# A change to a kernel

A Trainium2 kernel in raw Bass. Each change is traced through the code before it is run; then its result is given, and at the end why.

## The inputs

From the reference program:

~~~python
kernel_name = 'mk_vit_tower_d2_tok_img1024_r4_897436'
~~~

The reference program's inputs, by name, type and shape:

~~~text
x: float32 [32, 3, 96, 96]
L0_tok_W_lin: float32 [256, 768]
L0_tok_b_lin: float32 [256]
L0_tok_class_token: float32 [1, 1, 256]
L0_tok_position_embeddings: float32 [1, 37, 256]
L0_attn_cond_in_W: float32 [256, 128]
L0_attn_rot_theta: float32 [64]
L0_attn_cond_norm_w: float32 [128]
L0_attn_delta_W: float32 [128, 784]
L0_attn_qkv_ramp_logit: float32 [3, 256]
L0_attn_beta_ramp_logit: float32 [16]
L0_attn_ctrl_W: float32 [256, 1056]
L0_attn_ctrl_b: float32 [1056]
L0_attn_q_conv_w: float32 [256, 4]
L0_attn_k_conv_w: float32 [256, 4]
L0_attn_v_conv_w: float32 [256, 4]
L0_attn_out_norm_w: float32 [16]
L0_attn_out_proj_W: float32 [256, 256]
L0_attn_out_proj_b: float32 [256]
L0_ffn_w1: float32 [1024, 256]
L0_ffn_conv_w: float32 [1024, 1, 3]
L0_ffn_conv_b: float32 [1024]
L0_ffn_w2: float32 [256, 1024]
L1_attn_Wq: float32 [16, 16, 256]
L1_attn_bq: float32 [16, 16]
L1_attn_Wk: float32 [16, 16, 256]
L1_attn_bk: float32 [16, 16]
L1_attn_Wv: float32 [16, 16, 256]
L1_attn_bv: float32 [16, 16]
L1_ffn_gate_w: float32 [32, 256]
L1_ffn_gate_bias: float32 [32]
L1_ffn_w_gate: float32 [32, 128, 256]
L1_ffn_w_up: float32 [32, 128, 256]
L1_ffn_w_down: float32 [32, 256, 128]
L1_ffn_sh_gate: float32 [256, 256]
L1_ffn_sh_up: float32 [256, 256]
L1_ffn_sh_down: float32 [256, 256]
~~~

## The kernel

This version passes the check below. Parts that the changes do not touch are left out, as marked.

~~~python
from contextlib import ExitStack
import numpy as np
import concourse.bass as bass
from concourse import mybir
F32, F16, BF16 = mybir.dt.float32, mybir.dt.float16, mybir.dt.bfloat16
ALU = mybir.AluOpType
ACT = mybir.ActivationFunctionType
AX = mybir.AxisListType.X
B, S, D, H = 32, 37, 256, 16
DH = D // H
T = B * S
NP = S - 1
FK = 3 * 16 * 16 // 128
NCH = 4
BC = B // NCH
CH = BC * S
HG, HJ = 4, 4
BW = 128
HID = 1024
FC = HID // 128
NE, NX = 32, 34
NT = (T + 127) // 128
TP = NT * 128
LAST = T - (NT - 1) * 128
BP = B // 2
HALF = T // 2
HT = (HALF + 127) // 128
LEAD = 6
MAGIC = 12582912.0
NEG = -1.0e30
WS = 256.0
AS = 16.0
TWO_PI_HI, TWO_PI_LO = 6.28125, 0.0019353071795864769
SMALL = {}
# ... lines 35 to 39 left out
NSMALL = _at
EVENTS = (
# ... lines 42 to 47 left out
    + [f"ln{i}_{k}" for i in range(1, 5) for k in ("sq", "rec", "xh", "xl")]
    + ["states", "csq", "crec", "chh", "chl", "dbh", "dbl"]
    + ["conv", "post", "qksq", "qkrec", "kqh", "kql", "vh", "vl"]
    + ["decay", "km", "u", "later", "added", "prodq", "o", "qcol", "qadded", "ocopy", "oread",
       "osq", "oms", "ors", "on", "ogh", "ogl"]
    + ["wsum", "wq", "xabs", "am1", "mx1_tok", "xq", "fy", "fconv", "sil", "fabs", "am2", "mx2_tok", "scaled", "hq", "taps"]
    + ["pad1", "qk1h", "qk1l", "v1h", "km1", "psub", "pexp", "pth"]
    + ["combine", "shared_one", "whi", "wsc", "wlo", "gu", "silu", "t1", "a", "ah", "al", "dn", "res"]
)
def plan_tiles():
    place, count = {}, {"act": 0, "dve": 0, "oq": 0}
    def add(key, who):
        count[who] += 1
        place[key] = (len(place), who, count[who])
    def norm(name):
        for q in range(NCH):
            add((name, "m", q), "dve")
        add((name, "v"), "act")
        for q in range(NCH):
            add((name, "r", q), "dve")
# ... lines 68 to 96 left out
                add(("A", j, c, n), "act")
        for n in range(7):
            add(("AT", j, n), "dve")
    for g in range(1, len(GROUPS)):
        place[("W", g)] = (len(place), "sub", GROUPS[g][0])
    for g in QGROUPS:
        add(("oq", g), "oq")
    add(("ws",), "dve")
# ... lines 105 to 109 left out
    def token_max(name):
        for n in range(3):
            add((name, "t", n), "dve")
        for n in range(3):
            add((name, "r", n), "act")
        for n in range(3):
            add((name, "m", n), "act")
# ... lines 117 to 149 left out
        add(("hR", n), "act")
    return place
GROUPS = [(t, min(t + 8, S)) for t in range(0, S, 8)]
QGROUPS = [4]
OPARTS = [0, 32, S]
QROWS = GROUPS[QGROUPS[0]][0]
RING, QRING, QLAG = 6, 4, 3
FORDER = [("f1", 0)] + [x for f in range(1, FC, 2) for x in
                        [("f1", f)] + ([("f1", f + 1)] if f + 1 < FC else []) + [("fc", f)]]
SCALED = (2, 4, 6)
SSPLIT = [3, 3, 3, 3, 3, 1]
PROBE = {"s1": ("op", 1, NCH - 1), "s2": ("f2", 1, NCH - 1), "s3": ("OT", 7)}
ASPLIT = [6, 6, 5, 5, 5, 5]
ASTART = [sum(ASPLIT[:i]) for i in range(len(ASPLIT))]
def tower(nc, a, out, probe=None):
    place = plan_tiles()
    order = list(place)
    with ExitStack() as ctx:
        def sb(name, shape, dt=F32):
            return ctx.enter_context(nc.sbuf_tensor(name, shape, dt))
        def sem(name):
            return ctx.enter_context(nc.semaphore(name))
        ev = {name: sem(name) for name in EVENTS}
        own = {e: sem("own_" + e) for e in ("act", "dve", "pool")}
        filled = {"act": sem("filled_act"), "dve": sem("filled_dve")}
        emptied = {"act": sem("emptied_act"), "dve": sem("emptied_dve"), "sub": ev["u"], "oq": ev["oread"]}
        psum = ctx.enter_context(nc.psum_tensor("psum", [128, 8, 512], F32))
        banks = [psum[:, i] for i in range(8)]
        def bank(key):
            return banks[place[key][0] % 8]
        def who(key):
            return place[key][1]
        def nth(key):
            return place[key][2]
        def full(eng, key):
            eng.wait_ge(filled[who(key)], nth(key))
        hT = sb("hT", [128, 2, T])
        xh = sb("xh", [128, 2, TP], F16)
        xl = sb("xl", [128, 2, TP], F16)
        ident = sb("ident", [128, 128])
# ... lines 190 to 198 left out
        ARENA = 44800
        arena = sb("arena", [128, ARENA])
        def carve(at, *shape, dt=F32, parts=128):
            n = int(np.prod(shape))
            words = n if dt == F32 else (n + 1) // 2
            assert at + words <= ARENA, (at, words)
            v = arena[0:parts, at:at + words]
            if dt != F32:
                v = v.bitcast(dt)
            names = "abcde"[:len(shape)]
            return v.rearrange(f"p ({' '.join(names)}) -> p {' '.join(names)}",
                               **{k: s for k, s in zip(names[1:], shape[1:])}) if len(shape) > 1 else v
        def sm(name, i=0, rows=slice(0, 128)):
            return small[rows, SMALL[name][0] + i:SMALL[name][0] + i + 1]
        def after(eng, key):
            eng.wait_ge(emptied[who(key)], nth(key))
        def cols(q, n=CH):
            return slice(q * n, (q + 1) * n)
        def seq(v):
            return v.rearrange("p (b s) -> p b s", s=S)
# ... lines 219 to 224 left out
        LN_AT = 34100
# ... lines 226 to 265 left out
        vl = carve(39264, 2, T, dt=F16)
        gb = carve(40448, 2, HJ, S)
        AB = carve(19100, HJ, 2, S, S)
        bvt = carve(11840, S, HJ, DH)
        ASB = carve(0, 2, S, 128, parts=74)
        KM = carve(30052, 2, B, 2, S, dt=F16)
        KML = carve(9472, 2, B, 2, S, dt=F16)
        ring = carve(0, RING, 512)
        inner = carve(3072, 7 * HJ * DH)
        qring = carve(8064, QRING, 320)
        prodq = carve(3968, 2, HJ * DH * QROWS)
        o = carve(9472, S, HJ, DH)
        osq = carve(30052, S, HJ, DH)
        oms = carve(15008, 2, S * HJ)
        gate = carve(40744, 2, T)
# ... lines 281 to 283 left out
        w1raw = carve(33340, 2, HID)
        w2raw = carve(35388, FC, D)
# ... lines 286 to 295 left out
        wsum = carve(18948, 4)
        wabs = carve(30052, 2048)
# ... lines 298 to 311 left out
        P_ = carve(14528, 2, BP, HG, 64)
# ... lines 313 to 319 left out
        WH = carve(0, NX // 2, 2, 3, D, dt=F16)
        WL = carve(13056, NX // 2, 2, 3, D, dt=F16)
# ... lines 322 to 324 left out
        t1 = carve(30016, HALF)
# ... lines 326 to 328 left out
        LG = 34352
# ... lines 330 to 348 left out
        comb_dram = nc.dram_tensor("comb", [NX // 2, 2, 2, HALF], F32).ap()
        def added_by(s_, g):
            return sum(len(GROUPS) - 1 - x // 8 for x in range(s_)) + g - s_ // 8
        def q_columns(s_):
            return [g for g in QGROUPS if s_ < GROUPS[g][1]]
        def column(eng, dst, kind, s_, t0, t1):
            w = t1 - t0
            a_ = AB[:, :, kind, t0:t1, s_].rearrange("p j t -> p t j").unsqueeze(3).to_broadcast([128, w, HJ, DH])
            u = bvt[:, s_].unsqueeze(1).to_broadcast([128, w, HJ, DH])
            return eng.tensor_tensor(dst[:, 0:w * HJ * DH].rearrange("p (t j v) -> p t j v", j=HJ, v=DH), a_, u,
                                     ALU.mult)
        block = ctx.enter_context(nc.Block())
        GATE_UP, ACC = 3, 0
        out_rows = out.rearrange("b s d -> (b s) d")
        def half_tiles(hf):
            return [(i, hf * HALF + 128 * i, min(128, HALF - 128 * i)) for i in range(HT)]
        def moe_sp(sp):
            def weights(i, s_):
                sp.dma_start(wraw[:, s_], a["wmoe"][i, s_]).then_inc(ev[f"wraw{s_}"], 16)
            def combine(hf, i, s_):
                sp.dma_start(cb_[:, s_], comb_dram[i, s_, hf:hf + 1].partition_broadcast(128)).then_inc(
                    ev[f"comb{s_}"], 16)
# ... lines 371 to 379 left out
            for hf in range(2):
                base = NX * hf
                for s_ in range(2):
                    if hf:
                        sp.wait_ge(ev["t1"], base - 1 + s_)
                    combine(hf, 0, s_)
                if hf == 0:
                    with sp.Fori(0, (NX - LEAD - 2) // 2) as i:
                        for s_ in range(2):
                            sp.wait_ge(ev["t1"], i * 2 + (s_ + 1))
                            combine(hf, i + 1, s_)
                            sp.wait_ge(ev["wlo"], i * 2 + (s_ + LEAD + 1))
# ... lines 392 to 409 left out
            def low(i, s_):
                return pool.tensor_tensor(WL[:, i, s_], wraw[:, s_], WH[:, i, s_], ALU.subtract)
# ... lines 412 to 419 left out
            def high(i, s_, count):
                act.wait_ge(ev[f"wraw{s_}"], count)
                act.activation(WH[:, i, s_], wraw[:, s_], ACT.Copy, scale=WS).then_inc(ev["whi"], 1)
                act.activation(wraw[:, s_], wraw[:, s_], ACT.Copy, scale=WS).then_inc(ev["wsc"], 1)
# ... lines 424 to 445 left out
            def turn(e2, s_, first, loop):
                act.wait_ge(ev["gu"], e2 + (s_ + 1))
                if not first or s_:
                    act.wait_ge(ev["a"], e2 + s_)
                act.activation(sg.rearrange("p (c t) -> p c t", c=2), psum[:, GATE_UP:GATE_UP + 2, 0:CH], ACT.Silu,
                               scale=1.0 / WS).then_inc(ev["silu"], 1)
                if not first:
                    act.wait_ge(ev["dn"], e2 + (s_ - 1))
                act.wait_ge(ev["a"], e2 + (s_ + 1))
                act.activation(ah[:, s_], t1, ACT.Copy).then_inc(ev["ah"], 1)
# ... lines 456 to 578 left out
            def down(hf, i, s_, e2, start=False, stop=False):
                pe.wait_ge(ev["al"], e2 + (s_ + 1))
                for t, _, m in half_tiles(0):
                    dst = psum[0:m, ACC + t // 2, (t % 2) * D:(t % 2) * D + D]
                    lo, hi = al[:, s_, 128 * t:128 * t + m], ah[:, s_, 128 * t:128 * t + m]
                    pe.matmul(dst, hi, WH[:, i, s_, 2], start=start and t % 2 == 0, stop=False, skip_group_check=True)
                    pe.matmul(dst, hi, WL[:, i, s_, 2], start=False, stop=False, skip_group_check=True)
                    ins = pe.matmul(dst, lo, WH[:, i, s_, 2], start=False, stop=stop, skip_group_check=True)
                ins.then_inc(ev["dn"], 1)
# ... lines 588 to 602 left out
            def load(dst, src, name):
                sp.dma_start(dst, src).then_inc(ev[name], 16)
# ... lines 605 to 631 left out
        def _(pool):
            chain = [0]
            def link(ins, hold=True):
                chain[0] += 1
                ins.then_inc(own["pool"], 1)
                if hold:
                    pool.wait_ge(own["pool"], chain[0])
            link(pool.memset(ident[:], 1.0))
            link(pool.affine_select(out=ident[:], in_=ident[:], pattern=[[-1, 128]], compare_op=ALU.is_equal, fill=0.0,
                                 base=0, channel_multiplier=1))
            link(pool.tensor_copy(identh[:], ident[:]))
            link(pool.memset(mean_ones[:], 1.0 / D))
            link(pool.memset(spread[:], 1.0 / 32))
            link(pool.memset(hm[:], 1.0))
            link(pool.affine_select(out=hm[:], in_=hm[:], pattern=[[-16, 8]], compare_op=ALU.is_ge, fill=0.0, base=0,
# ... lines 647 to 682 left out
            for j in range(HJ):
                bt = gb[:, 1, j, :].unsqueeze(2).to_broadcast([128, S, S])
                pool.tensor_tensor(AB[:, j, 0], dq[:, j], bt, ALU.mult).then_inc(ev["decay"], 1)
                pool.wait_ge(ev["decay"], j + 1)
            after(pool, ("AT", HJ - 1, 6))
            m = 0
            for s_ in range(S):
                if s_:
                    pool.wait_ge(ev["u"], s_)
                if s_ < QROWS:
                    if s_ >= 2:
                        pool.wait_ge(ev["o"], s_ - 1)
                    w = s_ + 1
                    dst = prodq[:, s_ % 2, 0:HJ * DH * w].rearrange("p (s j v) -> p s j v", j=HJ, v=DH)
                    aq = AB[:, :, 1, s_, 0:w].rearrange("p j s -> p s j").unsqueeze(3).to_broadcast([128, w, HJ, DH])
                    pool.tensor_tensor(dst, aq, bvt[:, 0:w], ALU.mult).then_inc(
                        ev["prodq"], 1)
                for g in q_columns(s_):
                    if m >= QRING:
                        pool.wait_ge(ev["qadded"], m - QRING + 1)
                    column(pool, qring[:, m % QRING], 1, s_, max(s_, GROUPS[g][0]), GROUPS[g][1]).then_inc(
                        ev["qcol"], 1)
                    m += 1
            after(pool, ("op", 1, NCH - 1))
            for i in range(FC // 2):
                for k in range(3):
# ... lines 709 to 724 left out
        def _(act):
            chain = [0]
            def link(ins, hold=True):
                chain[0] += 1
                ins.then_inc(own["act"], 1)
                if hold:
                    act.wait_ge(own["act"], chain[0])
            def norm(name, split=True):
                for q in range(NCH):
                    after(act, (name, "m", q))
                    act.activation(sq[:, :, cols(q)], xc[:, :, cols(q)], ACT.Square).then_inc(ev[name + "_sq"], 1)
                full(act, (name, "v"))
                act.activation(sd, bank((name, "v"))[:, 0:CH], ACT.Sqrt, bias=eps[:, 0:1]).then_inc(emptied["act"], 1)
                for q in range(NCH):
                    after(act, (name, "r", q))
                    if split:
                        act.activation(xh[:, :, cols(q)], xc[:, :, cols(q)], ACT.Copy).then_inc(ev[name + "_xh"], 1)
            act.wait_ge(ev["l_wlin"], 16)
            act.activation(wlinh, wlin, ACT.Copy).then_inc(ev["wlinh"], 1)
            for q in range(NCH):
                act.wait_ge(ev[f"l_x{q}"], 16)
# ... lines 746 to 782 left out
            def through_silu(m):
                act.wait_ge(ev["conv"], m + 1)
                act.activation(post[:, m], acc[:, m % 2], ACT.Silu).then_inc(ev["post"], 1)
                act.wait_ge(ev["post"], m + 1)
                if m < 4:
                    act.activation(squares[:, m], post[:, m], ACT.Square).then_inc(ev["qksq"], 1)
                else:
                    act.activation(vh[:, m - 4], post[:, m], ACT.Copy).then_inc(ev["vh"], 1)
            act.wait_ge(ev["ln1_xl"], NCH)
            for m in range(6):
# ... lines 793 to 809 left out
            for m in range(4):
                after(act, ("n2r", m, NCH - 1))
                act.activation(kqh[:, m % 2, :, 1 - m // 2, :], seq(post[:, m]), ACT.Copy).then_inc(ev["kqh"], 1)
            for j in range(HJ):
                if j == 0:
# ... lines 815 to 818 left out
                for c in range(2):
                    for n in range(len(ASPLIT)):
                        full(act, ("A", j, c, n))
                        b0, nb = ASTART[n], ASPLIT[n]
                        src = bank(("A", j, c, n))[0:74, 0:nb * 74].rearrange("p (b g s) -> p g b s", b=nb, g=2)
                        dst = ASB[:, j % 2].rearrange("p s (g b) -> p g b s", g=HG)[:, 2 * c:2 * c + 2, b0:b0 + nb, :]
                        act.activation(dst, src, ACT.Copy).then_inc(emptied["act"], 1)
            for i, w in ((0, w1raw), (1, w2raw)):
                act.wait_ge(ev["l_w1"], 32)
                act.activation(wabs, w.rearrange("p a b -> p (a b)"), ACT.Abs,
                                        accum_out=wsum[:, i:i + 1]).then_inc(ev["wsum"], 1)
                act.wait_ge(ev["wsum"], i + 1)
            act.wait_ge(ev["o"], QROWS)
            act.activation(osq[:, 0:QROWS], o[:, 0:QROWS], ACT.Square).then_inc(ev["osq"], 1)
            for i, g in enumerate(QGROUPS):
                t0, t1 = GROUPS[g]
                act.wait_ge(ev["qadded"], sum(len(q_columns(x)) for x in range(t1)) - (len(q_columns(t1 - 1)) - 1))
                src = bank(("oq", g))[:, 0:64 * (t1 - t0)].rearrange("p (t j v) -> p t j v", j=HJ, v=DH)
                act.activation(o[:, t0:t1], src, ACT.Copy).then_inc(ev["ocopy"], 1)
                act.activation(osq[:, t0:t1], src, ACT.Square).then_inc(ev["oread"], 1)
            for i in range(2):
                act.wait_ge(ev["oms"], i + 1)
                act.activation(oms[:, 1, OPARTS[i] * HJ:OPARTS[i + 1] * HJ], oms[:, 0, OPARTS[i] * HJ:OPARTS[i + 1] * HJ],
                               ACT.Sqrt, scale=1.0 / DH, bias=eps[:, 1:2]).then_inc(ev["ors"], 1)
            after(act, ("oT", 9))
            for q in range(NCH):
                act.activation(ogh[:, :, cols(q)], og[:, :, cols(q)], ACT.Copy).then_inc(ev["ogh"], 1)
            def token_max(name):
                for kind, dst in (("r", rcb), ("m", mxb)):
                    for n in range(3):
                        w = min(512, T - 512 * n)
                        full(act, (name, kind, n))
                        act.activation(dst[:, 512 * n:512 * n + w], bank((name, kind, n))[:, 0:w], ACT.Copy).then_inc(emptied["act"], 1)
            norm("ln2", split=False)
            act.activation(sq, xc, ACT.Abs).then_inc(ev["xabs"], 1)
            token_max("mx1")
            for f in range(0, FC, 2):
# ... lines 856 to 907 left out
        def _(dve):
            chain = [0]
            def link(ins, hold=True):
                chain[0] += 1
                ins.then_inc(own["dve"], 1)
                if hold:
                    dve.wait_ge(own["dve"], chain[0])
# ... lines 915 to 936 left out
            def low_images(q):
                dve.wait_ge(ev["xth"], q + 1)
                dve.tensor_tensor(xtl[:, :, cols(q, n)], xraw[:, :, cols(q, n)], xth[:, :, cols(q, n)],
                                           ALU.subtract).then_inc(ev["xtl"], 1)
                dve.wait_ge(ev["xtl"], q + 1)
# ... lines 942 to 958 left out
            def tok_evac(q):
                for c in range(2):
                    full(dve, ("tok", c, q))
                    pc = small[:, pos0 + c * S + 1:pos0 + (c + 1) * S]
                    dve.tensor_tensor(seq(hT[:, c])[:, q * BC:(q + 1) * BC, 1:S],
                                              bank(("tok", c, q))[:, 0:n].rearrange("p (b s) -> p b s", s=NP),
                                              pc.unsqueeze(1).to_broadcast([128, BC, NP]), ALU.add).then_inc(emptied["dve"], 1)
                    after(dve, ("tok", c, q))
# ... lines 967 to 988 left out
            def by_pos(x):
                return x.unsqueeze(1).to_broadcast([128, B, S])
# ... lines 991 to 1035 left out
            def low_qk(m):
                dve.wait_ge(ev["kqh"], m + 1)
                kq = 1 - m // 2
                dve.tensor_tensor(kql[:, m % 2, :, kq, :], seq(post[:, m]), kqh[:, m % 2, :, kq, :],
                                           ALU.subtract).then_inc(ev["kql"], 1)
# ... lines 1041 to 1051 left out
            for n_ in range(5):
# ... lines 1053 to 1055 left out
                dve.tensor_tensor(bvt[:, t0:t0 + nt], bank(("vT", n_))[:, 0:nt * 64].rearrange(
                    "p (t j v) -> p t j v", j=HJ, v=DH), beta, ALU.mult).then_inc(emptied["dve"], 1)
                after(dve, ("vT", n_))
            def mask_keys(j):
                if j:
                    full(dve, ("A", j - 1, 1, len(ASPLIT) - 1))
                for c in range(2):
                    for g_ in range(2):
# ... lines 1064 to 1066 left out
                        if c and g_:
                            ins.then_inc(ev["km"], 1)
                            dve.wait_ge(ev["km"], j + 1)
                        else:
                            link(ins, hold=False)
            dve.wait_ge(ev["vl"], 2)
            mask_keys(0)
            for j in range(HJ):
                if j + 1 < HJ:
                    mask_keys(j + 1)
                for n_ in range(7):
                    s0, ns = 6 * n_, min(6, S - 6 * n_)
                    full(dve, ("AT", j, n_))
                    dve.wait_ge(ev["decay"], j + 1)
                    dst = AB[:, j, :, :, s0:s0 + ns].rearrange("p i t s -> p s i t")
                    dve.tensor_tensor(dst, bank(("AT", j, n_))[:, 0:ns * 74].rearrange(
# ... lines 1083 to 1085 left out
            def reduce_o(t):
                dve.wait_ge(ev["prodq"], t + 1)
                w = t + 1
                dve.tensor_reduce(o[:, t], prodq[:, t % 2, 0:HJ * DH * w].rearrange(
                    "p (s j v) -> p j v s", j=HJ, v=DH), AX, ALU.add).then_inc(ev["o"], 1)
            n_ = 0
            for g, (g0, g1) in enumerate(GROUPS):
                if g:
                    dve.wait_ge(ev["added"], added_by(g0 - 1, g))
                    rows = bvt[:, g0:g1].rearrange("p t j v -> p (t j v)")
                    dve.tensor_tensor(rows, rows, bank(("W", g))[:, 0:64 * (g1 - g0)], ALU.subtract).then_inc(ev["u"], 1)
                for s_ in range(g0, g1):
                    if s_:
                        dve.wait_ge(ev["u"], s_)
                    inside = s_ + 1 < g1
                    if inside:
                        link(column(dve, inner, 0, s_, s_ + 1, g1), hold=False)
                        inner_done = chain[0]
                    for g2 in range(g + 1, len(GROUPS)):
                        if n_ >= RING:
                            dve.wait_ge(ev["added"], n_ - RING + 1)
                        column(dve, ring[:, n_ % RING], 0, s_, *GROUPS[g2]).then_inc(ev["later"], 1)
                        n_ += 1
                        if inside and g2 == g + 1:
                            break
                    if inside:
                        dve.wait_ge(own["dve"], inner_done)
                        rows = bvt[:, s_ + 1:g1].rearrange("p t j v -> p (t j v)")
                        dve.tensor_tensor(rows, rows, inner[:, 0:64 * (g1 - s_ - 1)], ALU.subtract).then_inc(ev["u"], 1)
                        for g2 in range(g + 2, len(GROUPS)):
                            if n_ >= RING:
                                dve.wait_ge(ev["added"], n_ - RING + 1)
                            column(dve, ring[:, n_ % RING], 0, s_, *GROUPS[g2]).then_inc(ev["later"], 1)
                            n_ += 1
                    if 1 <= s_ <= QROWS:
                        reduce_o(s_ - 1)
            def quantise():
                full(dve, ("ws",))
                dve.tensor_scalar(wsum[:, 2:4], bank(("ws",))[:, 0:2], 1.0 / HID, 1e-5, ALU.mult, ALU.max).then_inc(emptied["dve"], 1)
                after(dve, ("ws",))
                link(dve.reciprocal(wsum[:, 0:2], wsum[:, 2:4]))
                for i, (w, wq) in enumerate(((w1raw, w1q), (w2raw, w2q))):
                    flat = w.rearrange("p a b -> p (a b)")
                    link(dve.tensor_scalar(flat, flat, wsum[:, i:i + 1], MAGIC, ALU.mult, ALU.add))
                    link(dve.tensor_scalar(flat, flat, -MAGIC, 1.0, ALU.add, ALU.min))
                    dve.tensor_scalar(wq.rearrange("p a b -> p (a b)"), flat, -1.0, None, ALU.max).then_inc(ev["wq"], 1)
                    dve.wait_ge(ev["wq"], i + 1)
            for i in range(2):
                ts = slice(OPARTS[i], OPARTS[i + 1])
                tj = slice(OPARTS[i] * HJ, OPARTS[i + 1] * HJ)
                dve.wait_ge(ev["osq"], 1)
                if i:
                    dve.wait_ge(ev["oread"], len(QGROUPS))
                dve.tensor_reduce(oms[:, 0, tj].rearrange("p (t j) -> p t j", j=HJ), osq[:, ts], AX, ALU.add).then_inc(
                    ev["oms"], 1)
            for i in range(2):
# ... lines 1142 to 1145 left out
                if i:
                    dve.wait_ge(ev["ocopy"], len(QGROUPS))
                dve.tensor_tensor(o[:, ts], o[:, ts], oms[:, 0, tj].rearrange("p (t j) -> p t j", j=HJ).unsqueeze(
                    3).to_broadcast([128, OPARTS[i + 1] - OPARTS[i], HJ, DH]), ALU.mult).then_inc(ev["on"], 1)
                dve.wait_ge(ev["on"], i + 1)
            quantise()
            for n_ in range(10):
# ... lines 1153 to 1201 left out
            def largest(f):
                dve.wait_ge(ev["fabs"], f + 1)
                dve.tensor_tensor(am, fab[:, 0] if f == 0 else am, fab[:, f % 2], ALU.max).then_inc(ev["am2"], 1)
                dve.wait_ge(ev["am2"], f + 1)
# ... lines 1206 to 1262 left out
            def mask1(j):
                if j:
                    dve.wait_ge(filled["dve"], nth(("S", j - 1, len(SSPLIT) - 1)))
                for c in range(2):
                    for g_ in range(2):
                        one = hm[:, 4 * g_ + j:4 * g_ + j + 1]
                        link(dve.tensor_scalar(km1[:, c, :, g_, :], seq(k1h[:, c]), one, None, ALU.mult), hold=False)
                        dve.tensor_scalar(km1l[:, c, :, g_, :], seq(k1l[:, c]), one, None, ALU.mult).then_inc(ev["km1"], 1)
# ... lines 1271 to 1275 left out
                    dve.tensor_tensor(x, bank(("S", j, n))[0:101, 0:148 * k].rearrange("p (x s) -> p x s", s=S),
                                              causal[0:101].unsqueeze(1).to_broadcast([101, 4 * k, S]), ALU.add).then_inc(emptied["dve"], 1)
# ... lines 1278 to 1325 left out
        def _(pe):
            def fill(key):
                n = place[key][0]
                if n >= 8:
                    after(pe, order[n - 8])
                return banks[n % 8]
            def product(dst, wh, wl, mh, ml, start, stop):
                pe.matmul(dst, wh, mh, start=start, stop=False)
                pe.matmul(dst, wh, ml, start=False, stop=False)
                return pe.matmul(dst, wl, mh, start=False, stop=stop)
# ... lines 1336 to 1395 left out
            def control(ps, w, wd, q):
                for k in range(2):
                    product(ps, ctrlh[:, k, w], ctrll[:, k, w], xh[:, k, cols(q)], xl[:, k, cols(q)], k == 0, False)
                return product(ps, dwh[:, wd], dwl[:, wd], chh[:, cols(q)], chl[:, cols(q)], False, True)
# ... lines 1400 to 1430 left out
            for n_ in range(5):
                ps = fill(("vT", n_))
                for t in range(8 * n_, min(8 * n_ + 8, S)):
                    for hg in range(HG):
# ... lines 1435 to 1437 left out
                        ins = pe.matmul(dst, seq(vl[:, hg // 2])[:, :, t], pick, start=False, stop=True)
                ins.then_inc(filled[who(("vT", n_))], 1)
            for j in range(HJ):
                pe.wait_ge(ev["km"], j + 1)
                for c in range(2):
                    for n_, nb in enumerate(ASPLIT):
# ... lines 1444 to 1455 left out
                        ins = pe.transpose(ps[:, 74 * (s_ % 6):74 * (s_ % 6) + 74], ASB[:, j % 2, s_, :],
                                           ident[0:74, 0:74])
                    ins.then_inc(filled[who(("AT", j, n_))], 1)
            n_, m = 0, 0
            for s_ in range(S + QLAG):
                if s_ < S:
                    for g in range(s_ // 8 + 1, len(GROUPS)):
                        bk = fill(("W", g)) if s_ == 0 else bank(("W", g))
                        w = 64 * (GROUPS[g][1] - GROUPS[g][0])
                        pe.wait_ge(ev["later"], n_ + 1)
                        pe.matmul(bk[:, 0:w], ident[:], ring[:, n_ % RING, 0:w], start=s_ == 0,
                                  stop=s_ + 1 == GROUPS[g][0], skip_group_check=True).then_inc(ev["added"], 1)
                        n_ += 1
                x = s_ - QLAG
                for g in q_columns(x) if x >= 0 else []:
                    bk = fill(("oq", g)) if x == 0 else bank(("oq", g))
                    t0, (g0, g1) = max(x, GROUPS[g][0]), GROUPS[g]
                    pe.wait_ge(ev["qcol"], m + 1)
                    pe.matmul(bk[:, 64 * (t0 - g0):64 * (g1 - g0)], ident[:], qring[:, m % QRING, 0:64 * (g1 - t0)],
                              start=x == 0, stop=x + 1 == g1, skip_group_check=True).then_inc(ev["qadded"], 1)
                    m += 1
            pe.wait_ge(ev["wsum"], 2)
            pe.matmul(fill(("ws",))[:, 0:2], mean_ones[:], wsum[:, 0:2], start=True, stop=True).then_inc(filled[who(("ws",))], 1)
            for n_ in range(10):
                if n_ in (0, 8):
                    pe.wait_ge(ev["on"], 1 + n_ // 8)
                ps = fill(("oT", n_))
                for t in range(4 * n_, min(4 * n_ + 4, S)):
                    ins = pe.transpose(ps[0:64, 128 * (t % 4):128 * (t % 4) + 128],
# ... lines 1485 to 1496 left out
            def token_max(name):
# ... lines 1498 to 1504 left out
                for kind, row in (("r", 1), ("m", 3)):
                    for n in range(3):
                        bk = fill((name, kind, n))
                        for i in range(4 * n, min(4 * n + 4, NT)):
                            w = min(128, T - 128 * i)
                            ins = pe.matmul(bk[:, 128 * (i % 4):128 * (i % 4) + w],
                                            mxt[0:w, row, i:i + 1].to_broadcast([w, 128]), ident[0:w, 0:w],
                                            start=True, stop=True)
                        ins.then_inc(filled[who((name, kind, n))], 1)
            norm("ln2", lambda q: ("op", 1, q))
            pe.wait_ge(ev["am1"], 1)
# ... lines 1516 to 1629 left out
def lay_out(i):
# ... lines 1631 to 1656 left out
    def put(name, v):
        s[:v.shape[0], SMALL[name][0]:SMALL[name][1]] = v
# ... lines 1659 to 1676 left out
    put("onw", np.tile(f["L0_attn_out_norm_w"], 128 // DH).reshape(128, 1))
    a["small"] = s
    return a
def kernel(**inputs):
    import concourse.bacc as _bacc
    from concourse.bass_utils import run_bass_kernel_spmd as _run
    nc = _bacc.Bacc("TRN2", target_bir_lowering=False, num_devices=1)
    arrays = {"in_" + n: v for n, v in lay_out(inputs).items()}
    a = {n[3:]: nc.dram_tensor(n, v.shape, mybir.dt.from_np(v.dtype), kind="ExternalInput").ap()
         for n, v in arrays.items()}
    out = nc.dram_tensor("out", (B, S, D), F32, kind="ExternalOutput").ap()
    tower(nc, a, out)
    r = _run(nc, [arrays], core_ids=[0])
    return r.results[0]["out"]
~~~

## The check

Each version is built for the chip and then run in the instruction-level simulator with its race detector on. The run must end, and the outputs must be finite and agree with the reference within bounds. A version can fail by a data race, a semaphore race, a deadlock, NaN or inf, wrong values, a read of memory that it has not written, or a refusal by the build. The simulator fills memory that was never written with NaN and refuses most reads of bytes that still belong to an earlier tile.

## Change 1, to the kernel above

~~~diff
--- before.py
+++ after.py
@@ -48,7 +48,7 @@
     + [f"ln{i}_{k}" for i in range(1, 5) for k in ("sq", "rec", "xh", "xl")]
     + ["states", "csq", "crec", "chh", "chl", "dbh", "dbl"]
     + ["conv", "post", "qksq", "qkrec", "kqh", "kql", "vh", "vl"]
-    + ["decay", "km", "u", "later", "added", "prodq", "o", "qcol", "qadded", "ocopy", "oread",
+    + ["decay", "km", "rload", "u", "bcopy", "ucopy", "later", "added", "prodq", "o", "qcol", "qadded", "ocopy", "oread",
        "osq", "oms", "ors", "on", "ogh", "ogl"]
     + ["wsum", "wq", "xabs", "am1", "mx1_tok", "xq", "fy", "fconv", "sil", "fabs", "am2", "mx2_tok", "scaled", "hq", "taps"]
     + ["pad1", "qk1h", "qk1l", "v1h", "km1", "psub", "pexp", "pth"]
@@ -97,8 +97,8 @@
                 add(("A", j, c, n), "act")
         for n in range(7):
             add(("AT", j, n), "dve")
-    for g in range(1, len(GROUPS)):
-        place[("W", g)] = (len(place), "sub", GROUPS[g][0])
+    for g in range(len(GROUPS)):
+        place[("R", g)] = (len(place), "row", GROUPS[g][1])
     for g in QGROUPS:
         add(("oq", g), "oq")
     add(("ws",), "dve")
@@ -150,10 +150,23 @@
         add(("hR", n), "act")
     return place
 GROUPS = [(t, min(t + 8, S)) for t in range(0, S, 8)]
-QGROUPS = [4]
-OPARTS = [0, 32, S]
+QGROUPS = [3, 4]
 QROWS = GROUPS[QGROUPS[0]][0]
-RING, QRING, QLAG = 6, 4, 3
+OPARTS = [0, QROWS, S]
+QWIDE = 64 * (S - QROWS)
+RING, QRING = 3, 3
+def q_until(s_):
+    if s_ >= 24:
+        return min(s_ + 1, 18 + ((s_ - 23) * 19 + 12) // 13)
+    return max(0, 9 * (s_ - 3) // 10)
+def later_ops(s_):
+    g = s_ // 8 + 1
+    n = len(GROUPS)
+    if g == n:
+        return []
+    return [(g, g + 1), (g + 1, n)] if s_ + 1 == GROUPS[g][0] and g + 1 < n else [(g, n)]
+def finals(s_):
+    return s_ - s_ // 8
 FORDER = [("f1", 0)] + [x for f in range(1, FC, 2) for x in
                         [("f1", f)] + ([("f1", f + 1)] if f + 1 < FC else []) + [("fc", f)]]
 SCALED = (2, 4, 6)
@@ -172,7 +185,7 @@
         ev = {name: sem(name) for name in EVENTS}
         own = {e: sem("own_" + e) for e in ("act", "dve", "pool")}
         filled = {"act": sem("filled_act"), "dve": sem("filled_dve")}
-        emptied = {"act": sem("emptied_act"), "dve": sem("emptied_dve"), "sub": ev["u"], "oq": ev["oread"]}
+        emptied = {"act": sem("emptied_act"), "dve": sem("emptied_dve"), "row": ev["bcopy"], "oq": ev["oread"]}
         psum = ctx.enter_context(nc.psum_tensor("psum", [128, 8, 512], F32))
         banks = [psum[:, i] for i in range(8)]
         def bank(key):
@@ -266,15 +279,17 @@
         vl = carve(39264, 2, T, dt=F16)
         gb = carve(40448, 2, HJ, S)
         AB = carve(19100, HJ, 2, S, S)
-        bvt = carve(11840, S, HJ, DH)
+        bvt = carve(12032, S, HJ, DH)
         ASB = carve(0, 2, S, 128, parts=74)
         KM = carve(30052, 2, B, 2, S, dt=F16)
         KML = carve(9472, 2, B, 2, S, dt=F16)
-        ring = carve(0, RING, 512)
-        inner = carve(3072, 7 * HJ * DH)
-        qring = carve(8064, QRING, 320)
-        prodq = carve(3968, 2, HJ * DH * QROWS)
-        o = carve(9472, S, HJ, DH)
+        ring = carve(0, RING, 64 * (S - 8))
+        prodq = carve(5568, 2, HJ * DH * QROWS)
+        qring = carve(37436, QRING, QWIDE)
+        inner = carve(40260, 7 * HJ * DH)
+        o = carve(9664, S, HJ, DH)
+        ut = carve(15400, HJ, DH, S)
+        negident = carve(44300, 128)
         osq = carve(30052, S, HJ, DH)
         oms = carve(15008, 2, S * HJ)
         gate = carve(40744, 2, T)
@@ -349,12 +364,13 @@
         comb_dram = nc.dram_tensor("comb", [NX // 2, 2, 2, HALF], F32).ap()
         def added_by(s_, g):
             return sum(len(GROUPS) - 1 - x // 8 for x in range(s_)) + g - s_ // 8
-        def q_columns(s_):
-            return [g for g in QGROUPS if s_ < GROUPS[g][1]]
-        def column(eng, dst, kind, s_, t0, t1):
+        def row(s_, n=1):
+            g = s_ // 8
+            return bank(("R", g))[:, 64 * (s_ - 8 * g):64 * (s_ - 8 * g + n)]
+        def column(eng, dst, kind, s_, t0, t1, u):
             w = t1 - t0
             a_ = AB[:, :, kind, t0:t1, s_].rearrange("p j t -> p t j").unsqueeze(3).to_broadcast([128, w, HJ, DH])
-            u = bvt[:, s_].unsqueeze(1).to_broadcast([128, w, HJ, DH])
+            u = u.unsqueeze(1).to_broadcast([128, w, HJ, DH])
             return eng.tensor_tensor(dst[:, 0:w * HJ * DH].rearrange("p (t j v) -> p t j v", j=HJ, v=DH), a_, u,
                                      ALU.mult)
         block = ctx.enter_context(nc.Block())
@@ -640,6 +656,7 @@
             link(pool.affine_select(out=ident[:], in_=ident[:], pattern=[[-1, 128]], compare_op=ALU.is_equal, fill=0.0,
                                  base=0, channel_multiplier=1))
             link(pool.tensor_copy(identh[:], ident[:]))
+            link(pool.tensor_scalar(negident, ident[:], -1.0, None, ALU.mult))
             link(pool.memset(mean_ones[:], 1.0 / D))
             link(pool.memset(spread[:], 1.0 / 32))
             link(pool.memset(hm[:], 1.0))
@@ -685,24 +702,19 @@
                 pool.tensor_tensor(AB[:, j, 0], dq[:, j], bt, ALU.mult).then_inc(ev["decay"], 1)
                 pool.wait_ge(ev["decay"], j + 1)
             after(pool, ("AT", HJ - 1, 6))
-            m = 0
             for s_ in range(S):
-                if s_:
-                    pool.wait_ge(ev["u"], s_)
+                pool.wait_ge(ev["ucopy"], s_ + 1)
                 if s_ < QROWS:
                     if s_ >= 2:
                         pool.wait_ge(ev["o"], s_ - 1)
                     w = s_ + 1
-                    dst = prodq[:, s_ % 2, 0:HJ * DH * w].rearrange("p (s j v) -> p s j v", j=HJ, v=DH)
-                    aq = AB[:, :, 1, s_, 0:w].rearrange("p j s -> p s j").unsqueeze(3).to_broadcast([128, w, HJ, DH])
-                    pool.tensor_tensor(dst, aq, bvt[:, 0:w], ALU.mult).then_inc(
-                        ev["prodq"], 1)
-                for g in q_columns(s_):
-                    if m >= QRING:
-                        pool.wait_ge(ev["qadded"], m - QRING + 1)
-                    column(pool, qring[:, m % QRING], 1, s_, max(s_, GROUPS[g][0]), GROUPS[g][1]).then_inc(
-                        ev["qcol"], 1)
-                    m += 1
+                    dst = prodq[:, s_ % 2, 0:HJ * DH * w].rearrange("p (j v s) -> p j v s", j=HJ, v=DH)
+                    aq = AB[:, :, 1, s_, 0:w].unsqueeze(2).to_broadcast([128, HJ, DH, w])
+                    pool.tensor_tensor(dst, aq, ut[:, :, :, 0:w], ALU.mult).then_inc(ev["prodq"], 1)
+                for x in range(q_until(s_ - 1), q_until(s_)):
+                    if x >= QRING:
+                        pool.wait_ge(ev["qadded"], x - QRING + 1)
+                    column(pool, qring[:, x % QRING], 1, x, max(x, QROWS), S, bvt[:, x]).then_inc(ev["qcol"], 1)
             after(pool, ("op", 1, NCH - 1))
             for i in range(FC // 2):
                 for k in range(3):
@@ -823,16 +835,23 @@
                         src = bank(("A", j, c, n))[0:74, 0:nb * 74].rearrange("p (b g s) -> p g b s", b=nb, g=2)
                         dst = ASB[:, j % 2].rearrange("p s (g b) -> p g b s", g=HG)[:, 2 * c:2 * c + 2, b0:b0 + nb, :]
                         act.activation(dst, src, ACT.Copy).then_inc(emptied["act"], 1)
-            for i, w in ((0, w1raw), (1, w2raw)):
-                act.wait_ge(ev["l_w1"], 32)
-                act.activation(wabs, w.rearrange("p a b -> p (a b)"), ACT.Abs,
-                                        accum_out=wsum[:, i:i + 1]).then_inc(ev["wsum"], 1)
-                act.wait_ge(ev["wsum"], i + 1)
-            act.wait_ge(ev["o"], QROWS)
-            act.activation(osq[:, 0:QROWS], o[:, 0:QROWS], ACT.Square).then_inc(ev["osq"], 1)
+            def weight_sums():
+                for i, w in ((0, w1raw), (1, w2raw)):
+                    act.wait_ge(ev["l_w1"], 32)
+                    act.activation(wabs, w.rearrange("p a b -> p (a b)"), ACT.Abs,
+                                   accum_out=wsum[:, i:i + 1]).then_inc(ev["wsum"], 1)
+                    act.wait_ge(ev["wsum"], i + 1)
+            for s_ in range(S):
+                act.wait_ge(ev["bcopy"], s_ + 1)
+                act.activation(ut[:, :, :, s_], bvt[:, s_], ACT.Copy).then_inc(ev["ucopy"], 1)
+                if s_ == 12:
+                    weight_sums()
+                if s_ == QROWS + 4:
+                    act.wait_ge(ev["o"], QROWS)
+                    act.activation(osq[:, 0:QROWS], o[:, 0:QROWS], ACT.Square).then_inc(ev["osq"], 1)
             for i, g in enumerate(QGROUPS):
                 t0, t1 = GROUPS[g]
-                act.wait_ge(ev["qadded"], sum(len(q_columns(x)) for x in range(t1)) - (len(q_columns(t1 - 1)) - 1))
+                act.wait_ge(ev["qadded"], t1)
                 src = bank(("oq", g))[:, 0:64 * (t1 - t0)].rearrange("p (t j v) -> p t j v", j=HJ, v=DH)
                 act.activation(o[:, t0:t1], src, ACT.Copy).then_inc(ev["ocopy"], 1)
                 act.activation(osq[:, t0:t1], src, ACT.Square).then_inc(ev["oread"], 1)
@@ -1086,39 +1105,37 @@
             def reduce_o(t):
                 dve.wait_ge(ev["prodq"], t + 1)
                 w = t + 1
-                dve.tensor_reduce(o[:, t], prodq[:, t % 2, 0:HJ * DH * w].rearrange(
-                    "p (s j v) -> p j v s", j=HJ, v=DH), AX, ALU.add).then_inc(ev["o"], 1)
+                dve.tensor_reduce(o[:, t], prodq[:, t % 2, 0:HJ * DH * w].rearrange("p (j v s) -> p j v s", j=HJ, v=DH),
+                                  AX, ALU.add).then_inc(ev["o"], 1)
+            added_after = [added_by(s_, hi - 1) for s_ in range(S) for _, hi in later_ops(s_)]
             n_ = 0
-            for g, (g0, g1) in enumerate(GROUPS):
-                if g:
-                    dve.wait_ge(ev["added"], added_by(g0 - 1, g))
-                    rows = bvt[:, g0:g1].rearrange("p t j v -> p (t j v)")
-                    dve.tensor_tensor(rows, rows, bank(("W", g))[:, 0:64 * (g1 - g0)], ALU.subtract).then_inc(ev["u"], 1)
-                for s_ in range(g0, g1):
-                    if s_:
-                        dve.wait_ge(ev["u"], s_)
-                    inside = s_ + 1 < g1
-                    if inside:
-                        link(column(dve, inner, 0, s_, s_ + 1, g1), hold=False)
-                        inner_done = chain[0]
-                    for g2 in range(g + 1, len(GROUPS)):
-                        if n_ >= RING:
-                            dve.wait_ge(ev["added"], n_ - RING + 1)
-                        column(dve, ring[:, n_ % RING], 0, s_, *GROUPS[g2]).then_inc(ev["later"], 1)
-                        n_ += 1
-                        if inside and g2 == g + 1:
-                            break
-                    if inside:
-                        dve.wait_ge(own["dve"], inner_done)
-                        rows = bvt[:, s_ + 1:g1].rearrange("p t j v -> p (t j v)")
-                        dve.tensor_tensor(rows, rows, inner[:, 0:64 * (g1 - s_ - 1)], ALU.subtract).then_inc(ev["u"], 1)
-                        for g2 in range(g + 2, len(GROUPS)):
-                            if n_ >= RING:
-                                dve.wait_ge(ev["added"], n_ - RING + 1)
-                            column(dve, ring[:, n_ % RING], 0, s_, *GROUPS[g2]).then_inc(ev["later"], 1)
-                            n_ += 1
-                    if 1 <= s_ <= QROWS:
-                        reduce_o(s_ - 1)
+            for s_ in range(S):
+                g1 = GROUPS[s_ // 8][1]
+                u = row(s_).rearrange("p (j v) -> p j v", j=HJ)
+                inside = s_ + 1 < g1
+                g = s_ // 8
+                if s_ > 8 * g:
+                    dve.wait_ge(ev["u"], finals(s_))
+                elif g:
+                    dve.wait_ge(ev["added"], added_by(s_ - 1, g))
+                else:
+                    dve.wait_ge(ev["rload"], len(GROUPS))
+                dve.tensor_copy(bvt[:, s_], u).then_inc(ev["bcopy"], 1)
+                if inside:
+                    link(column(dve, inner, 0, s_, s_ + 1, g1, u), hold=False)
+                    inner_done = chain[0]
+                    if 2 <= s_ < QROWS + 2:
+                        reduce_o(s_ - 2)
+                    dve.wait_ge(own["dve"], inner_done)
+                    rest = row(s_ + 1, g1 - s_ - 1)
+                    dve.tensor_tensor(rest, rest, inner[:, 0:64 * (g1 - s_ - 1)], ALU.subtract).then_inc(ev["u"], 1)
+                for lo, hi in later_ops(s_):
+                    if n_ >= RING:
+                        dve.wait_ge(ev["added"], added_after[n_ - RING])
+                    column(dve, ring[:, n_ % RING], 0, s_, GROUPS[lo][0], GROUPS[hi - 1][1], u).then_inc(ev["later"], 1)
+                    n_ += 1
+                if not inside and 2 <= s_ < QROWS + 2:
+                    reduce_o(s_ - 2)
             def quantise():
                 full(dve, ("ws",))
                 dve.tensor_scalar(wsum[:, 2:4], bank(("ws",))[:, 0:2], 1.0 / HID, 1e-5, ALU.mult, ALU.max).then_inc(emptied["dve"], 1)
@@ -1456,29 +1473,37 @@
                         ins = pe.transpose(ps[:, 74 * (s_ % 6):74 * (s_ % 6) + 74], ASB[:, j % 2, s_, :],
                                            ident[0:74, 0:74])
                     ins.then_inc(filled[who(("AT", j, n_))], 1)
-            n_, m = 0, 0
-            for s_ in range(S + QLAG):
-                if s_ < S:
-                    for g in range(s_ // 8 + 1, len(GROUPS)):
-                        bk = fill(("W", g)) if s_ == 0 else bank(("W", g))
-                        w = 64 * (GROUPS[g][1] - GROUPS[g][0])
-                        pe.wait_ge(ev["later"], n_ + 1)
-                        pe.matmul(bk[:, 0:w], ident[:], ring[:, n_ % RING, 0:w], start=s_ == 0,
-                                  stop=s_ + 1 == GROUPS[g][0], skip_group_check=True).then_inc(ev["added"], 1)
-                        n_ += 1
-                x = s_ - QLAG
-                for g in q_columns(x) if x >= 0 else []:
-                    bk = fill(("oq", g)) if x == 0 else bank(("oq", g))
-                    t0, (g0, g1) = max(x, GROUPS[g][0]), GROUPS[g]
-                    pe.wait_ge(ev["qcol"], m + 1)
-                    pe.matmul(bk[:, 64 * (t0 - g0):64 * (g1 - g0)], ident[:], qring[:, m % QRING, 0:64 * (g1 - t0)],
-                              start=x == 0, stop=x + 1 == g1, skip_group_check=True).then_inc(ev["qadded"], 1)
-                    m += 1
+            after(pe, ("vT", 4))
+            for g, (g0, g1) in enumerate(GROUPS):
+                w = 64 * (g1 - g0)
+                pe.matmul(fill(("R", g))[:, 0:w], ident[:], bvt[:, g0:g1].rearrange("p t j v -> p (t j v)"), start=True,
+                          stop=g == 0, skip_group_check=True).then_inc(ev["rload"], 1)
+            oq = [fill(("oq", g)) for g in QGROUPS]
+            n_ = 0
+            for s_ in range(S + 2):
+                for lo, hi in later_ops(s_) if s_ < S else []:
+                    pe.wait_ge(ev["later"], n_ + 1)
+                    for g in range(lo, hi):
+                        (g0, g1), base = GROUPS[g], GROUPS[lo][0]
+                        pe.matmul(row(g0, g1 - g0), negident, ring[:, n_ % RING, 64 * (g0 - base):64 * (g1 - base)],
+                                  start=False, stop=s_ + 1 == g0, skip_group_check=True).then_inc(ev["added"], 1)
+                    n_ += 1
+                for x in range(q_until(s_ - 3), q_until(s_ - 2)) if s_ >= 2 else []:
+                    at = max(x, QROWS)
+                    pe.wait_ge(ev["qcol"], x + 1)
+                    for bk, g in zip(oq, QGROUPS):
+                        g0, g1 = GROUPS[g]
+                        t0 = max(x, g0)
+                        if x < g1:
+                            ins = pe.matmul(bk[:, 64 * (t0 - g0):64 * (g1 - g0)], ident[:],
+                                            qring[:, x % QRING, 64 * (t0 - at):64 * (g1 - at)],
+                                            start=x == 0, stop=x + 1 == g1, skip_group_check=True)
+                    ins.then_inc(ev["qadded"], 1)
             pe.wait_ge(ev["wsum"], 2)
             pe.matmul(fill(("ws",))[:, 0:2], mean_ones[:], wsum[:, 0:2], start=True, stop=True).then_inc(filled[who(("ws",))], 1)
             for n_ in range(10):
-                if n_ in (0, 8):
-                    pe.wait_ge(ev["on"], 1 + n_ // 8)
+                if n_ in (0, QROWS // 4):
+                    pe.wait_ge(ev["on"], 1 + n_ // (QROWS // 4))
                 ps = fill(("oT", n_))
                 for t in range(4 * n_, min(4 * n_ + 4, S)):
                     ins = pe.transpose(ps[0:64, 128 * (t % 4):128 * (t % 4) + 128],
~~~

### Trace

1. The diff in order.
   - EVENTS: adds rload, bcopy, ucopy.
   - plan_tiles: five R tiles of kind "row" replace four W tiles. QGROUPS is [3, 4], QROWS 24, OPARTS [0, 24, 37], RING and QRING 3. q_until, later_ops and finals are new.
   - emptied["row"] is bcopy.
   - Carves: bvt, ring, prodq, qring, inner and o move; ut and negident are new.
   - row() is new; column takes u.
   - Pool: one linked setup operation, new prodq layout, paced q columns.
   - ACT: ut copies, weight sums at step 12, osq at step 28.
   - DVE: group rows live and are solved in PSUM.
   - PE: loads R, adds negated columns, adds q columns; the oT wait moves to tile 6.

2. Carves, in words. ring 0..5568, prodq 5568..8640, o 9664..12032, bvt 12032..14400, oms 15008..15304, ut 15400..17768, wsum 18948, AB 19100..30052. qring is 37436..39932 and starts where w2raw ends (35388 + 2048). inner is 40260..40708, below gate at 40744. Does a new buffer cover live data? ring and prodq cover ASB (0..9472). DVE has waited for the last AT fill and pool for its evacuation, so PE has finished reading. qring and inner cover parts of vl (39264..40448), which PE reads for vT before those AT tiles. inner also covers gb up to 40744, but DVE waited `ev["decay"], j + 1` for all four j, so pool's gb reads are over. o covers KML, read by PE before AT. Tenants of ut, negident (44300..44428) and 37436..39264 in left-out carve lines cannot be tested.

3. negident is one more `link` before mean_ones, so later own["pool"] counts rise by one. Printed pool waits use chain[0] and follow. A constant in a left-out line cannot be checked. For negident itself, the four decay signals are later on pool, each earlier setup link was held, and DVE waits on decay before the AT evacuations and hence before "later". PE's first negident read follows `ev["later"]`.

4. PSUM slots. If R0 is n, R1..R4 are n+1..n+4, oq3 n+5, oq4 n+6, ws n+7, oT0 n+8. The eight predecessors of R0..ws are A(3,1,5) and AT(3,0)..AT(3,6), all evacuated without needing the scan. "row" counts as emptied at bcopy, yet the columns at s=7 read row(7) after bcopy 8. Could oT0 refill R0 too soon? PE first waits `ev["on"], 1`, which DVE raises after its whole scan. Closed.

5. R load. `after(pe, ("vT", 4))` orders the bvt writes. Each bank gets start=True over its used columns (512, or 320 for R4), setting the accumulate bits. DVE waits rload 5 before its first bvt overwrite. Later PE adds use start=False before DVE has written that bank, so they accumulate on PE-written data. The Trainium skill's PSUM page says DVE writes leave those bits alone. DVE writes bank g only after PE's last add to it.

6. That last claim, in numbers. At s=7 later_ops gives (1,2) and (2,5). Steps 0..6 each add 4, so R1's final add is number 29; added_by(7,1) = 28+1 = 29. For s=31, (4,5) gives 7·... the sum 8·4+8·3+8·2+7·1 = 79, plus 1 = 80, all adds. Hence DVE in bank g never meets PE there; PE is in higher banks or oq banks. No same-bank collision.

7. Inside a group. finals(s) = s − s//8: s=1 gives 1, s=9 gives 8 (updates at 0..6 and 8), s=36 gives 32 (36 steps less 7, 15, 23, 31). Each waits for the subtraction that produced the row. Does inner get rewritten while read? The subtraction of s−1 is waited as u; at s=8 the last one was at s=6, waited at s=7. The subtraction itself waits inner_done. Operands: tensor_copy, column and subtract each have one PSUM input and fp32 outputs, legal for DVE.

8. Ring slots. Op n waits added_after[n−3], which is the count after the last group of op n−3: s=6 gives 28, s=7 gives 29 then 32. PE takes slices relative to GROUPS[lo][0], matching column's start; widest is 29·64 = 1856, the slot size.

9. ut and prodq. ACT waits bcopy s+1, then writes ut[..., s]; pool waits ucopy s+1 and reads 0:s+1. ACT may write column s+1 during pool's read: interleaved addresses but distinct bytes. prodq slot s%2 waits o ≥ s−1, exactly reduce_o(s−2), which DVE does at step s after bcopy. DVE at s=2 wants prodq 1, needing only ucopy 1. DVE reduces 0..23 over s=2..25; both sides use layout (j v s). GpSimd touches only SBUF: ut and bvt replace the PSUM rows.

10. q pacing. q_until: 0 up to s=4, 18 at 23, then 20, 21, 23, 24, 26 for 24..28, and 35, 36, 37 at 34..36. Every x ≤ s, so bvt[:, x] is final. PE at s+2 takes that range, ending at s=38 with 37. Can three qring slots block? Two-step growth is at most 3 (20−17, 23−20, 35−32), so pool at step s needs only columns through q_until(s−2), which PE does at step s after "later" of step s. DVE's later operations at s need prodq of step s−2, issued by pool before that stall. PE at step s waits only for pool step s−2. No cycle. qadded rises once per x; ACT waits 32 and 37, and for x ≥ 32 ins comes from the oq4 matmul. ACT reads oq3 while PE writes oq4: different banks.

11. ACT and tail. At step 28 ACT waits o 24, which needs ucopy 24, already given. Weight sums at step 12 wait only for the load and themselves. wabs and osq share 30052 on ACT, separated by the wsum wait. osq is written for 0..24 and then by group, matching OPARTS. oT tile 6 starts at token 24 and waits on 2. That part holds.

12. Weighing. The riskiest new access is DVE's in-place PSUM subtraction beside PE accumulation; `dve.wait_ge(ev["added"], added_by(s_ - 1, g))` closes it. Remaining doubt is in unseen carves and setup counts around ut, negident and own["pool"]. The printed lines show no failure, so a pass is forecast.

Verdict before the run: it passes the check (chance of passing: 81 in 100).

### Result

The version passed the check. It also gave the right result on a Trainium2 chip.

## Why change 1 passed

A near version failed with a data race:

~~~text
PsumBankConflict: PSUM bank conflict (core 0): Activation READ(psum) and the earlier DVE READ(psum) both use PSUM bank 5, partitions 0-31, and nothing orders them: the earlier instruction is DVE instruction #181 and engine Activation is only synchronized with DVE instructions through #174.
Prior Instruction I-1906 : DVE TensorTensor wait:S[u]>=1 out=[dt.float32@arena_set+40260:[[44800, 128], [1, 384]]] in=[dt.float32@arena_set+19175:[[44800, 128], [37, 6], [2738, 4], [0, 16]], dt.float32@psum_set+2624:[[4096, 128], [0, 6], [1, 64]]] op=AluOpType.mult  update:S[own_dve]++1
[cut]
~~~

From that version to this one (the hunks that bear on the fault; one other is left out):

~~~diff
--- before.py
+++ after.py
@@ -368,12 +368,4 @@
             g = s_ // 8
             return bank(("R", g))[:, 64 * (s_ - 8 * g):64 * (s_ - 8 * g + n)]
-        def row_ready(eng, s_):
-            g = s_ // 8
-            if s_ > 8 * g:
-                eng.wait_ge(ev["u"], finals(s_))
-            elif g:
-                eng.wait_ge(ev["added"], added_by(s_ - 1, g))
-            else:
-                eng.wait_ge(ev["rload"], 1)
         def column(eng, dst, kind, s_, t0, t1, u):
             w = t1 - t0
@@ -850,10 +842,7 @@
                                    accum_out=wsum[:, i:i + 1]).then_inc(ev["wsum"], 1)
                     act.wait_ge(ev["wsum"], i + 1)
-            act.wait_ge(ev["rload"], len(GROUPS))
             for s_ in range(S):
-                row_ready(act, s_)
-                src = row(s_).rearrange("p (j v) -> p j v", j=HJ)
-                act.activation(bvt[:, s_], src, ACT.Copy).then_inc(ev["bcopy"], 1)
-                act.activation(ut[:, :, :, s_], src, ACT.Copy).then_inc(ev["ucopy"], 1)
+                act.wait_ge(ev["bcopy"], s_ + 1)
+                act.activation(ut[:, :, :, s_], bvt[:, s_], ACT.Copy).then_inc(ev["ucopy"], 1)
                 if s_ == 12:
                     weight_sums()
@@ -1125,5 +1114,12 @@
                 u = row(s_).rearrange("p (j v) -> p j v", j=HJ)
                 inside = s_ + 1 < g1
-                row_ready(dve, s_)
+                g = s_ // 8
+                if s_ > 8 * g:
+                    dve.wait_ge(ev["u"], finals(s_))
+                elif g:
+                    dve.wait_ge(ev["added"], added_by(s_ - 1, g))
+                else:
+                    dve.wait_ge(ev["rload"], len(GROUPS))
+                dve.tensor_copy(bvt[:, s_], u).then_inc(ev["bcopy"], 1)
                 if inside:
                     link(column(dve, inner, 0, s_, s_ + 1, g1, u), hold=False)
~~~

The easiest place to break was the second reader of the solved rows. ACT needs each row in `ut`, and the row lives in a PSUM bank that DVE is still reading and rewriting.

Here DVE alone reads it: `dve.tensor_copy(bvt[:, s_], u)`. ACT waits `ev["bcopy"], s_ + 1` and copies `bvt[:, s_]`, which is SBUF.

The near version gave ACT and DVE the same `row_ready` condition and let ACT copy `row(s_)` itself. The printed DVE instruction has offset 19175 = 19100 + 2·37 + 1 and psum 2624 = 5·512 + 64. So it is `column` for step 1, with six targets, reading bank 5. The message names only an Activation READ of psum; ACT is synchronized only through #174, so it is likely ACT's copy of `row(0)`. That copy waits only for `rload`, so nothing orders ACT behind that column.

The deciding rule is that two engines may not be in one bank and quadrant unordered, reads included. The message states it for the checker. The Trainium skill's PSUM page reports hardware collisions for ScalarE reads with VectorE reads too. The near version on a chip: not run.

PE stays apart from DVE through `dve.wait_ge(ev["added"], added_by(s_ - 1, g))`.

The trace in hindsight. The forecast was right. Step 6 decided it for PE against DVE, and step 7 for DVE's own order inside a group; recounting gives the same 29, 80 and 32.

Step 1 lists `ring` among the carves that move; it stays at 0 and only changes its shape. Step 2 is false in one number: "inner also covers gb up to 40744". `inner` ends at 40260 + 448 = 40708; its closing line, the decay waits, still holds.

The gap is ACT against DVE. Step 9 follows `bcopy` to `ut` for data order, but no step asks whether ACT touches a row bank, which is where the near version failed. Step 12 ranked PE's accumulation as riskiest instead.

Steps 2 and 3 left unseen carves and own["pool"] counts open; the pass settles those for this version.

To carry over. When a value being solved stays in PSUM and several engines need it, list every engine that reads its bank, reads against reads included. Check that a wait orders each pair, or that the second engine reads an SBUF copy.
